# A change to a kernel

A Trainium2 kernel in raw Bass. Each change is traced through the code before it is run; then its result is given, and at the end why.

## The inputs

From the reference program:

~~~python
kernel_name = 'mk_adj_resnorm_d2_adj_r2_c0c3eb'
_drawn_inputs = setup_inputs
def setup_inputs(seed: int=0):
    np.random.seed(seed)
    _w = jnp.asarray
    def _rec_inputs():
        import jax
        import jax.numpy as jnp
        _gk = jax.random.key(seed)
        x = -8.776e-05 + 1 * jax.random.normal(jax.random.fold_in(_gk, 1), (4096, 128), jnp.float32)
        _a = jax.random.bernoulli(jax.random.fold_in(_gk, 2), 0.000976562, (4096, 4096))
        _a = jnp.logical_or(_a, jnp.eye(4096, dtype=bool))
        _af = _a.astype(jnp.float32)
        _af = _af * jax.random.uniform(jax.random.fold_in(_gk, 3), (4096, 4096), jnp.float32, 0.05, 1)
        adj = _af
        return (x, adj)
    x, adj = _rec_inputs()
    def _L0_gnn_setup():
        import jax, jax.numpy as jnp
        import numpy as np
        N = 10000
        D = 128
        F = 128
        K = F // 8
        key = jax.random.key(seed)
        k1, k2, k3, k4, k5 = jax.random.split(key, 5)
        h = jax.random.normal(k1, (N, D), dtype=jnp.float32)
        adj = jax.random.uniform(k2, (N, N), dtype=jnp.float32)
        W1 = jax.random.normal(k3, (D, K), dtype=jnp.float32) * 0.05
        W2 = jax.random.normal(k4, (K, D, F), dtype=jnp.float32) * 0.05
        b = jax.random.normal(k5, (K, F), dtype=jnp.float32) * 0.05
        return {'h': h, 'adj': adj, 'W1': W1, 'W2': W2, 'b': b}
    _L0_gnn_all = _L0_gnn_setup()
    _L0_gnn_in = {k: v for k, v in _L0_gnn_all.items() if k in ('W1', 'W2', 'b')}
    del _L0_gnn_all
    def _L1_gnn_setup():
        import jax, jax.numpy as jnp
        import numpy as np
        N = 4096
        D = 128
        CUTOFF = 1.0
        MU = 1.0
        SIGMA = 0.5
        def sensitivity(r, mu, sigma):
            return jnp.exp(-(1.0 / r - 1.0 / mu) ** 2 / (2.0 * sigma * sigma))
        key = jax.random.key(seed)
        k_z, k_d, k_w = jax.random.split(key, 3)
        z = jax.random.normal(k_z, (N, D), dtype=jnp.float32)
        dist_matrix = jax.random.uniform(k_d, (N, N), dtype=jnp.float32) * 2.0 + 0.05
        W = jax.random.normal(k_w, (D, D), dtype=jnp.float32)
        B = jnp.zeros((D,), dtype=jnp.float32)
        return {'z': z, 'dist_matrix': dist_matrix, 'W': W, 'B': B}
    _L1_gnn_all = _L1_gnn_setup()
    _L1_gnn_in = {k: v for k, v in _L1_gnn_all.items() if k in ('W', 'B')}
    del _L1_gnn_all
    return {'x': x, 'adj': adj, 'L0_gnn_W1': _L0_gnn_in['W1'], 'L0_gnn_W2': _L0_gnn_in['W2'], 'L0_gnn_b': _L0_gnn_in['b'], 'L1_gnn_W': _L1_gnn_in['W'], 'L1_gnn_B': _L1_gnn_in['B']}
def setup_inputs(seed=0):
    import zlib
    import numpy as np
    out = dict(_drawn_inputs(seed))
    spreads = {'L1_gnn_B': (0.0, 0.592)}
    factors = {}
    for name, (base, spread) in spreads.items():
        noise = np.random.default_rng([zlib.crc32(name.encode()), seed]).standard_normal(out[name].shape)
        drawn = base * np.exp(spread * noise) if base else spread * noise
        out[name] = jnp.asarray(drawn.astype(out[name].dtype))
    for name, factor in factors.items():
        out[name] = (out[name] * factor).astype(out[name].dtype)
    return out
~~~

## The kernel

This version passes the check below.

~~~python
from contextlib import ExitStack
import concourse.bass as bass
from concourse import mybir
F32 = mybir.dt.float32
F32R = mybir.dt.float32r
ALU = mybir.AluOpType
ACT = mybir.ActivationFunctionType
P = 128
CH = 4
BW = CH * P
EPS = 1e-5
TINY = 2.0 ** -60
SCALE_STEP = 0
ACT_ROUNDS = (0, 2, 4, 6)
VECTOR_SPLITS = (0, 1, 2, 3, 4, 5, 6, 7)
RING = 4
LAG = 3
LEAD = 1
SPLIT_LEAD = 3
ROW_LEAD = 5
COL_LEAD = 3
L1_BANKS = 4
EARLY = 5
TAIL_LAG = 2
MEAN_LAG = 1
SQUARE_LAG = 2
SCALE_LAG = 3
def at_least(engine, semaphore, count):
    if not isinstance(count, int) or count > 0:
        engine.wait_ge(semaphore, count)
def block_of(tensor, index):
    return tensor[:, bass.ds(index * BW, BW)]
def gnn_kernel(nc, adjT, xT, W1, W1T, W2, b0, W, B, outT):
    NB = adjT.shape[0]
    K = W1.shape[1]
    D = xT.shape[0]
    N = NB * BW
    KG = CH
    QUARTERS = K // KG
    HALF = CH // 2
    GROUPS = HALF * QUARTERS
    STEPS = HALF * (K + 1)
    FOLDS = HALF * (K.bit_length() - 1)
    assert D == P and xT.shape[1] == N and NB % RING == 0 and NB % 2 == 0
    with ExitStack() as ctx:
        def sb(name, shape, dt=F32, stack=ctx):
            return stack.enter_context(nc.sbuf_tensor(name, shape, dt))
        def psum(name, shape, stack=ctx):
            return stack.enter_context(nc.psum_tensor(name, shape, F32))
        def sem(name):
            return ctx.enter_context(nc.semaphore(name))
        x0_hi = sb("x0_hi", [P, NB * CH, P], F32R)
        x0_lo = sb("x0_lo", [P, NB * CH, P], F32R)
        sumT = sb("sumT", [P, N])
        row_in = sb("row_in", [P, RING, CH, BW])
        col_in = sb("col_in", [P, RING, CH, BW])
        wts = sb("wts", [P, RING, CH, BW])
        x_row = sb("x_row", [P, BW])
        W_sb = sb("W_sb", [P, P])
        W1_sb = sb("W1_sb", [P, K])
        W1T_sb = sb("W1T_sb", [K, P])
        b0_sb = sb("b0_sb", [K, P])
        W1b = sb("W1b", [P, P])
        B_sb = sb("B_sb", [P, CH, P])
        mean_w = sb("mean_w", [P, P])
        node = sb("node", [P, 2, CH, K])
        with ExitStack() as first:
            W2_hi = sb("W2_hi", [P, K, P], F32R, first)
            W2_lo = sb("W2_lo", [P, K, P], F32R, first)
            x_in = sb("x_in", [P, 2, BW], F32, first)
            x_hi = sb("x_hi", [P, 2, BW], F32R, first)
            x_lo = sb("x_lo", [P, 2, BW], F32R, first)
            x0_acc = sb("x0_acc", [P, 2, CH, P], F32, first)
            part_acc = sb("part_acc", [P, HALF, 2, P], F32, first)
            prods = sb("prods", [P, HALF, K, P], F32, first)
        adj_hi = sb("adj_hi", [P, 2, CH, BW], F32R)
        adj_lo = sb("adj_lo", [P, 2, CH, BW], F32R)
        y = sb("y", [P, BW])
        yc = sb("yc", [P, BW])
        sq = sb("sq", [P, BW])
        rstd = sb("rstd", [P, BW])
        x1T = sb("x1T", [P, BW])
        msg = sb("msg", [P, CH, P])
        W2_in = wts[:, 0, :, :].rearrange("p c (k f) -> p (c k) f", f=P)
        sq_f = [row_in[:, s, 0, :] for s in range(2)]
        rstd_f = [row_in[:, s, 1, :] for s in range(2)]
        acc_ps = psum("acc_ps", [P, BW])
        mean_ps = psum("mean_ps", [P, BW])
        node_ps = [acc_ps[:, 0:CH * K], mean_ps[:, 0:CH * K]]
        with ExitStack() as first:
            hw_ps = psum("hw_ps", [P, 2, 2, KG, P], first)
        l1_ps = psum("l1_ps", [P, L1_BANKS, BW])
        var_ps = psum("var_ps", [P, BW])
        msg_ps = psum("msg_ps", [P, CH, P])
        mean_f = [mean_ps[:, :], msg_ps[:, :, :].rearrange("p c f -> p (c f)")]
        var_f = [var_ps[:, :], acc_ps[:, :]]
        const_in = sem("const_in")
        w1_in = sem("w1_in")
        w2_in = sem("w2_in")
        x_in_sem = [sem(f"x_in_{s}") for s in range(2)]
        x_row_in = sem("x_row_in")
        row_tile_in = [sem(f"row_tile_in_{s}") for s in range(RING)]
        col_tile_in = [sem(f"col_tile_in_{s}") for s in range(RING)]
        mean_w_filled = sem("mean_w_filled")
        sum_cleared = sem("sum_cleared")
        w1b_made = sem("w1b_made")
        w1b_copied = sem("w1b_copied")
        w2_hi_made = sem("w2_hi_made")
        w2_lo_made = sem("w2_lo_made")
        x_hi_made = sem("x_hi_made")
        x_lo_made = sem("x_lo_made")
        node_made = sem("node_made")
        node_copied = sem("node_copied")
        hw_made = [sem(f"hw_made_{h}") for h in range(2)]
        prods_made = sem("prods_made")
        fold_step = sem("fold_step")
        sum_step = sem("sum_step")
        x0_hi_made = sem("x0_hi_made")
        x0_lo_made = sem("x0_lo_made")
        adj_hi_made = [sem(f"adj_hi_made_{s}") for s in range(2)]
        adj_lo_made = [sem(f"adj_lo_made_{s}") for s in range(2)]
        row_tile_done = sem("row_tile_done")
        acc_done = sem("acc_done")
        y_made = sem("y_made")
        mean_made = sem("mean_made")
        yc_made = sem("yc_made")
        sq_made = sem("sq_made")
        var_made = sem("var_made")
        ln_var_made = sem("ln_var_made")
        rstd_made = sem("rstd_made")
        x1_made = sem("x1_made")
        x1_added = sem("x1_added")
        msg_made = sem("msg_made")
        msg_copied = sem("msg_copied")
        ln_made = sem("ln_made")
        inv_made = sem("inv_made")
        square_made = sem("square_made")
        exp_made = sem("exp_made")
        wts_made = sem("wts_made")
        col_tile_done = sem("col_tile_done")
        sum_added = sem("sum_added")
        out_made = sem("out_made")
        out_stored = sem("out_stored")
        CONSTS = 4 * 16
        def row_tile_count(r, g):
            return 16 * (NB // RING * r + g // RING + 1)
        def numbered(c, u):
            return NB * c + u, u % RING, u % NB, c + u // NB
        def exists(r, g):
            return not isinstance(r, int) or 0 <= NB * r + g < NB * NB
        def is_early(c, u):
            return isinstance(c, int) and NB * c + u < RING
        def tail_tiles(g):
            if g == LAG - 2:
                return list(range(g - LAG, g - TAIL_LAG + 1))
            return [g - (LAG if g < LAG - 2 else TAIL_LAG)]
        def dve_steps(n):
            return KG * (n + 1) + (n + 1) // QUARTERS
        def lo_count(r, g):
            return NB // 2 * r + g // 2 + 1
        block = ctx.enter_context(nc.Block())
        @block.sync
        def _(sp):
            def load_row_tile(r, g):
                at_least(sp, adj_lo_made[g % 2], lo_count(r, g - RING))
                sp.dma_start(row_in[:, g % RING, :, :], adjT[r + g // NB, g % NB]).then_inc(row_tile_in[g % RING], 16)
            def load_col_tile(c, u):
                t, slot, j, col = numbered(c, u)
                at_least(sp, wts_made, t - RING + 1)
                sp.dma_start(col_in[:, slot, :, :], adjT[j, col]).then_inc(col_tile_in[slot], 16)
            def load_x_row(r):
                at_least(sp, y_made, r)
                sp.dma_start(x_row[:, :], block_of(xT, r)).then_inc(x_row_in, 16)
            def load_x(pair, s):
                g = pair * 2 + s
                at_least(sp, x_lo_made, g - 1)
                at_least(sp, node_made, g - 1)
                sp.dma_start(x_in[:, s, :], block_of(xT, g)).then_inc(x_in_sem[s], 16)
            sp.dma_start(W2_in, W2.rearrange("k c f -> c k f")).then_inc(w2_in, 16)
            load_x(0, 0)
            sp.dma_start(W1_sb[:, :], W1).then_inc(w1_in, 16)
            load_x(0, 1)
            sp.dma_start(W1T_sb[:, :], W1T).then_inc(const_in, 16)
            sp.dma_start(b0_sb[:, :], b0).then_inc(const_in, 16)
            sp.dma_start(W_sb[:, :], W).then_inc(const_in, 16)
            sp.dma_start(B_sb[:, :, :], B).then_inc(const_in, 16)
            load_x_row(0)
            for s in range(2):
                load_x(1, s)
            for g in range(RING):
                load_row_tile(0, g)
                load_col_tile(0, g)
            with sp.Fori(2, NB // 2) as pair:
                for s in range(2):
                    load_x(pair, s)
            for g in range(RING, ROW_LEAD):
                load_row_tile(0, g)
            def loads(r):
                if not isinstance(r, int) or 0 < r < NB:
                    load_x_row(r)
                for g in range(NB):
                    if exists(r, g + ROW_LEAD):
                        load_row_tile(r, g + ROW_LEAD)
                    if exists(r - 1, g + COL_LEAD) and not is_early(r - 1, g + COL_LEAD):
                        load_col_tile(r - 1, g + COL_LEAD)
            for r in (0, 1):
                loads(r)
            with sp.Fori(2, NB - 1) as r:
                loads(r)
            for r in (NB - 1, NB):
                loads(r)
            for j in range(NB):
                sp.wait_ge(out_made, j + 1)
                sp.dma_start(block_of(outT, j), block_of(sumT, j)).then_inc(out_stored, 16)
            sp.wait_ge(out_stored, 16 * NB)
        @block.tensor
        def _(pe):
            def node_product(pair, s):
                g = pair * 2 + s
                pe.wait_ge(x_in_sem[s], 16 * (pair + 1))
                at_least(pe, node_copied, g - 1)
                for c in range(CH):
                    mm = pe.matmul(node_ps[s][:, c * K:(c + 1) * K], x_in[:, s, c * P:(c + 1) * P], W1_sb[:, :],
                                   start=True, stop=True)
                mm.then_inc(node_made, 1)
            def hidden(pair, s):
                g = pair * 2 + s
                pe.wait_ge(x_lo_made, g + 1)
                for n in range(GROUPS):
                    for half in range(2):
                        c = HALF * half + n // QUARTERS
                        q = n % QUARTERS
                        if half == 0:
                            at_least(pe, sum_step, (g - int(n < 2)) * STEPS + dve_steps((n - 2) % GROUPS))
                        else:
                            at_least(pe, prods_made, g * GROUPS + n - 1)
                        out = hw_ps[:, half, n % 2, :, :]
                        nodes = slice(c * P, (c + 1) * P)
                        ks = slice(q * KG, (q + 1) * KG)
                        pe.matmul(out, x_hi[:, s, nodes], W2_hi[:, ks, :], start=True, stop=False)
                        pe.matmul(out, x_hi[:, s, nodes], W2_lo[:, ks, :], start=False, stop=False)
                        pe.matmul(out, x_lo[:, s, nodes], W2_hi[:, ks, :], start=False,
                                  stop=True).then_inc(hw_made[half], 1)
            def first_stage(pair, s):
                if not isinstance(pair, int) or pair * 2 + s + 1 < NB:
                    node_product(pair + s, 1 - s)
                hidden(pair, s)
            def row_tile(r, g):
                if g == 0:
                    at_least(pe, y_made, r)
                if isinstance(r, int) and r == 0:
                    pe.wait_ge(x0_lo_made, g + 1)
                pe.wait_ge(adj_lo_made[g % 2], lo_count(r, g))
                for c in range(CH):
                    k, s = g * CH + c, g % 2
                    pe.matmul(acc_ps[:, :], x0_hi[:, k, :], adj_hi[:, s, c, :], start=(g == 0 and c == 0), stop=False)
                    pe.matmul(acc_ps[:, :], x0_lo[:, k, :], adj_hi[:, s, c, :], start=False, stop=False)
                    mm = pe.matmul(acc_ps[:, :], x0_hi[:, k, :], adj_lo[:, s, c, :], start=False, stop=False)
                mm.then_inc(row_tile_done, 1)
            def node_bias(r):
                pe.wait_ge(x_row_in, 16 * (r + 1))
                if isinstance(r, int) and r == 0:
                    pe.wait_ge(w1b_copied, 1)
                pe.matmul(acc_ps[:, :], W1b[:, :], x_row[:, :], start=False, stop=True).then_inc(acc_done, 1)
            def mean(r):
                pe.wait_ge(y_made, r + 1)
                pe.matmul(mean_ps[:, :], mean_w[:, :], y[:, :], start=True, stop=True).then_inc(mean_made, 1)
            def variance(r):
                pe.wait_ge(sq_made, r + 1)
                pe.matmul(var_ps[:, :], mean_w[:, :], sq[:, :], start=True, stop=True).then_inc(var_made, 1)
            def messages(r):
                pe.wait_ge(x1_made, r + 1)
                for c in range(CH):
                    mm = pe.matmul(msg_ps[:, c, :], x1T[:, c * P:(c + 1) * P], W_sb[:, :], start=True, stop=True)
                mm.then_inc(msg_made, 1)
            def col_tile(c, u):
                t, slot, j, col = numbered(c, u)
                if j == 0:
                    pe.wait_ge(msg_copied, col + 1)
                at_least(pe, sum_added, t - L1_BANKS + 1)
                pe.wait_ge(wts_made, t + 1)
                for k in range(CH):
                    mm = pe.matmul(l1_ps[:, j % L1_BANKS, :], msg[:, k, :], wts[:, slot, k, :],
                                   start=(k == 0), stop=(k == CH - 1))
                mm.then_inc(col_tile_done, 1)
            def row(r):
                before = not isinstance(r, int) or r > 0
                for g in range(NB):
                    if before and g == LAG - 1:
                        messages(r - 1)
                    row_tile(r, g)
                    if g == NB - 1:
                        node_bias(r)
                    if exists(r - 1, g - LAG):
                        col_tile(r - 1, g - LAG)
                    if before and g == 0:
                        variance(r - 1)
                    if g == NB - 1:
                        mean(r)
            def tail(g):
                if g == LAG - 1:
                    messages(NB - 1)
                for u in tail_tiles(g):
                    if u < NB:
                        col_tile(NB - 1, u)
                if g == 0:
                    variance(NB - 1)
                i = g - TAIL_LAG - MEAN_LAG
                if 0 <= i < NB:
                    pe.wait_ge(sum_added, NB * (NB - 1) + i + 1)
                    pe.matmul(mean_f[i % 2], mean_w[:, :], block_of(sumT, i),
                              start=True, stop=True).then_inc(mean_made, 1)
                i = g - TAIL_LAG - SCALE_LAG
                if 0 <= i < NB:
                    pe.wait_ge(sq_made, NB + i + 1)
                    pe.matmul(var_f[i % 2], mean_w[:, :], sq_f[i % 2],
                              start=True, stop=True).then_inc(var_made, 1)
            pe.wait_ge(w1_in, 16)
            node_product(0, 0)
            pe.wait_ge(const_in, CONSTS)
            pe.matmul(var_ps[:, 0:P], W1T_sb[:, :], b0_sb[:, :], start=True, stop=True).then_inc(w1b_made, 1)
            pe.wait_ge(w2_lo_made, 1)
            for s in range(2):
                first_stage(0, s)
            with pe.Fori(1, NB // 2 - 1) as pair:
                for s in range(2):
                    first_stage(pair, s)
            for s in range(2):
                first_stage(NB // 2 - 1, s)
            pe.wait_ge(mean_w_filled, 1)
            for r in (0, 1):
                row(r)
            with pe.Fori(2, NB - 1) as r:
                row(r)
            row(NB - 1)
            for g in range(NB + TAIL_LAG + SCALE_LAG):
                tail(g)
        @block.scalar
        def _(act):
            def copy_node(g, s):
                act.wait_ge(node_made, g + 1)
                at_least(act, sum_step, (g - 1) * STEPS)
                at_least(act, prods_made, (g - 1) * GROUPS)
                act.activation(node[:, s, :, :], node_ps[s].rearrange("p (c k) -> p c k", k=K),
                               ACT.Copy).then_inc(node_copied, 1)
            def first_stage(pair, s):
                g = pair * 2 + s
                if not isinstance(pair, int) or g + 1 < NB:
                    copy_node(g + 1, 1 - s)
                act.wait_ge(node_copied, g + 1)
                for n in range(GROUPS):
                    c2, q = n // QUARTERS, n % QUARTERS
                    act.wait_ge(hw_made[1], g * GROUPS + n + 1)
                    if q == 0:
                        at_least(act, fold_step, (g - 1) * FOLDS + (c2 + 1) * FOLDS // HALF)
                    for kk in range(KG):
                        k = q * KG + kk
                        op = act.activation(prods[:, c2, k, :], hw_ps[:, 1, n % 2, kk, :], ACT.Copy,
                                            scale=node[:, s, HALF + c2, k:k + 1])
                    op.then_inc(prods_made, 1)
            def take_ln(c, u):
                t, slot, _, _ = numbered(c, u)
                act.wait_ge(col_tile_in[slot], 16 * (NB // RING * c + u // RING + 1))
                at_least(act, col_tile_done, t - RING + 1)
                act.activation(wts[:, slot, :, :], col_in[:, slot, :, :], ACT.Ln, bias=TINY).then_inc(ln_made, 1)
            def take_inverse(c, u):
                t, slot, _, _ = numbered(c, u)
                act.wait_ge(ln_made, t + 1)
                act.activation(wts[:, slot, :, :], wts[:, slot, :, :], ACT.Exp, scale=-1.0).then_inc(inv_made, 1)
            def take_exp(c, u):
                t, slot, _, _ = numbered(c, u)
                act.wait_ge(square_made, t + 1)
                act.activation(wts[:, slot, :, :], wts[:, slot, :, :], ACT.Exp, bias=-2.0,
                               scale=-2.0).then_inc(exp_made, 1)
            def round_adj(r, g):
                act.wait_ge(row_tile_in[g % RING], row_tile_count(r, g))
                at_least(act, row_tile_done, NB * r + g - 1)
                act.activation(adj_hi[:, g % 2, :, :], row_in[:, g % RING, :, :],
                               ACT.Copy).then_inc(adj_hi_made[g % 2], 1)
            def square(n, into, centred):
                act.wait_ge(yc_made, n + 1)
                act.activation(into, centred, ACT.Square).then_inc(sq_made, 1)
            def inverse_root(n, into, variance):
                act.wait_ge(var_made, n + 1)
                act.activation(into, variance, ACT.Ln, bias=EPS).then_inc(ln_var_made, 1)
                act.wait_ge(ln_var_made, n + 1)
                act.activation(into, into, ACT.Exp, scale=-0.5).then_inc(rstd_made, 1)
            act.preload_act_table_set("natural_log_exp_and_others")
            copy_node(0, 0)
            for s in range(2):
                first_stage(0, s)
            with act.Fori(1, NB // 2 - 1) as pair:
                for s in range(2):
                    first_stage(pair, s)
            for s in range(2):
                first_stage(NB // 2 - 1, s)
            for half in range(2):
                act.wait_ge(hw_made[half], NB * GROUPS)
            for g in range(SPLIT_LEAD):
                if g in ACT_ROUNDS:
                    round_adj(0, g)
            def row(r):
                before = not isinstance(r, int) or r > 0
                for g in range(NB):
                    c, u = (r - 1, g + LEAD) if before else (0, g + LEAD - EARLY)
                    starts = exists(c, u) and not (before and is_early(c, u))
                    if starts:
                        take_ln(c, u)
                    if before and g == 0:
                        inverse_root(r - 1, rstd[:, :], var_ps[:, :])
                    if starts:
                        take_inverse(c, u)
                    if g == NB - 1:
                        square(r, sq[:, :], yc[:, :])
                    if exists(c, u - 1) and not (before and is_early(c, u)):
                        take_exp(c, u - 1)
                    if exists(r, g + SPLIT_LEAD) and (g + SPLIT_LEAD) % NB in ACT_ROUNDS:
                        round_adj(r, g + SPLIT_LEAD)
            def tail(g):
                u = g + LEAD
                if u < NB:
                    take_ln(NB - 1, u)
                if g == 0:
                    inverse_root(NB - 1, rstd[:, :], var_ps[:, :])
                if u < NB:
                    take_inverse(NB - 1, u)
                if u - 1 < NB:
                    take_exp(NB - 1, u - 1)
                i = g - TAIL_LAG - SCALE_LAG
                if 0 <= i < NB:
                    inverse_root(NB + i, rstd_f[i % 2], var_f[i % 2])
            for r in (0, 1):
                row(r)
            with act.Fori(2, NB - 1) as r:
                row(r)
            row(NB - 1)
            for g in range(NB + TAIL_LAG + SCALE_LAG):
                tail(g)
        @block.vector
        def _(dve):
            def round_x(pair, s):
                g = pair * 2 + s
                dve.wait_ge(x_in_sem[s], 16 * (pair + 1))
                for half in range(2):
                    at_least(dve, hw_made[half], (g - 1) * GROUPS)
                dve.tensor_copy(x_hi[:, s, :], x_in[:, s, :]).then_inc(x_hi_made, 1)
                dve.wait_ge(x_hi_made, g + 1)
                dve.tensor_tensor(x_lo[:, s, :], x_in[:, s, :], x_hi[:, s, :], ALU.subtract).then_inc(x_lo_made, 1)
            def sum_over_k(g, s):
                dve.wait_ge(node_copied, g + 1)
                at_least(dve, x0_lo_made, g - 1)
                for n in range(GROUPS):
                    c, q = n // QUARTERS, n % QUARTERS
                    dve.wait_ge(hw_made[0], g * GROUPS + n + 1)
                    for kk in range(KG):
                        k = q * KG + kk
                        acc = part_acc[:, c, k % 2, :]
                        hw = hw_ps[:, 0, n % 2, kk, :]
                        scale = node[:, s, c, k:k + 1]
                        step = g * STEPS + c * (K + 1) + k
                        if k < 2:
                            dve.tensor_scalar(acc, hw, scale, None, ALU.mult).then_inc(sum_step, 1)
                        else:
                            dve.wait_ge(sum_step, step - 1)
                            dve.scalar_tensor_tensor(out=acc, in0=hw, scalar=scale, in1=acc, op0=ALU.mult,
                                                     op1=ALU.add).then_inc(sum_step, 1)
                    if q == QUARTERS - 1:
                        dve.wait_ge(sum_step, g * STEPS + c * (K + 1) + K)
                        dve.tensor_tensor(x0_acc[:, s, c, :], part_acc[:, c, 0, :], part_acc[:, c, 1, :],
                                          ALU.add).then_inc(sum_step, 1)
            def round_x0(g, s):
                dve.wait_ge(sum_step, (g + 1) * STEPS)
                dve.wait_ge(fold_step, (g + 1) * FOLDS)
                dve.tensor_copy(x0_hi[:, bass.ds(g * CH, CH), :], x0_acc[:, s, :, :]).then_inc(x0_hi_made, 1)
                dve.wait_ge(x0_hi_made, g + 1)
                dve.tensor_tensor(x0_lo[:, bass.ds(g * CH, CH), :], x0_acc[:, s, :, :],
                                  x0_hi[:, bass.ds(g * CH, CH), :], ALU.subtract).then_inc(x0_lo_made, 1)
            def first_stage(pair, s):
                g = pair * 2 + s
                if not isinstance(pair, int) or g + 1 < NB:
                    round_x(pair + s, 1 - s)
                sum_over_k(g, s)
                if not isinstance(pair, int) or g > 0:
                    round_x0(g - 1, 1 - s)
            def mask(c, u):
                t, slot, _, _ = numbered(c, u)
                dve.wait_ge(exp_made, t + 1)
                dve.scalar_tensor_tensor(out=wts[:, slot, :, :].rearrange("p c n -> p (c n)"),
                                         in0=col_in[:, slot, :, :].rearrange("p c n -> p (c n)"), scalar=1.0,
                                         in1=wts[:, slot, :, :].rearrange("p c n -> p (c n)"), op0=ALU.is_lt,
                                         op1=ALU.mult).then_inc(wts_made, 1)
            def take_square(c, u):
                t, slot, _, _ = numbered(c, u)
                dve.wait_ge(inv_made, t + 1)
                w = wts[:, slot, :, :].rearrange("p c n -> p (c n)")
                dve.scalar_tensor_tensor(out=w, in0=w, scalar=2.0, in1=w, op0=ALU.subtract,
                                         op1=ALU.mult).then_inc(square_made, 1)
            def round_adj(r, g):
                dve.wait_ge(row_tile_in[g % RING], row_tile_count(r, g))
                at_least(dve, row_tile_done, NB * r + g - 1)
                dve.tensor_copy(adj_hi[:, g % 2, :, :], row_in[:, g % RING, :, :]).then_inc(adj_hi_made[g % 2], 1)
            def split_adj(r, g):
                dve.wait_ge(adj_hi_made[g % 2], lo_count(r, g))
                dve.tensor_tensor(adj_lo[:, g % 2, :, :], row_in[:, g % RING, :, :], adj_hi[:, g % 2, :, :],
                                  ALU.subtract).then_inc(adj_lo_made[g % 2], 1)
            def residual(r):
                dve.wait_ge(acc_done, r + 1)
                dve.scalar_tensor_tensor(out=y[:, :], in0=acc_ps[:, :], scalar=0.0, in1=x_row[:, :], op0=ALU.max,
                                         op1=ALU.add).then_inc(y_made, 1)
            def centre(r):
                dve.wait_ge(mean_made, r + 1)
                dve.tensor_tensor(yc[:, :], y[:, :], mean_ps[:, :], ALU.subtract).then_inc(yc_made, 1)
            def scale_row(r):
                dve.wait_ge(rstd_made, r + 1)
                dve.tensor_tensor(x1T[:, :], yc[:, :], rstd[:, :], ALU.mult).then_inc(x1_made, 1)
                dve.wait_ge(x1_made, r + 1)
                if isinstance(r, int) and r == 0:
                    dve.wait_ge(sum_cleared, 1)
                at_least(dve, sum_added, r * NB + SCALE_STEP - LAG + 1)
                dve.tensor_tensor(block_of(sumT, r), block_of(sumT, r), x1T[:, :], ALU.add).then_inc(x1_added, 1)
            def copy_messages(r):
                dve.wait_ge(msg_made, r + 1)
                dve.tensor_tensor(msg[:, :, :], msg_ps[:, :, :], B_sb[:, :, :], ALU.add).then_inc(msg_copied, 1)
            def add_part(c, u):
                t, _, j, col = numbered(c, u)
                dve.wait_ge(col_tile_done, t + 1)
                if isinstance(c, int) and c == 0 and u == 0:
                    dve.wait_ge(sum_cleared, 1)
                at_least(dve, x1_added, c + int(u + LAG > SCALE_STEP))
                at_least(dve, sum_added, col * NB)
                dve.tensor_tensor(block_of(sumT, j), l1_ps[:, j % L1_BANKS, :], block_of(sumT, j),
                                  ALU.add).then_inc(sum_added, 1)
            dve.wait_ge(w2_in, 16)
            dve.tensor_copy(W2_hi[:, :, :], W2_in).then_inc(w2_hi_made, 1)
            round_x(0, 0)
            dve.wait_ge(w2_hi_made, 1)
            dve.tensor_tensor(W2_lo[:, :, :], W2_in, W2_hi[:, :, :], ALU.subtract).then_inc(w2_lo_made, 1)
            dve.wait_ge(w1b_made, 1)
            dve.tensor_copy(W1b[:, :], var_ps[:, 0:P]).then_inc(w1b_copied, 1)
            for s in range(2):
                first_stage(0, s)
            with dve.Fori(1, NB // 2 - 1) as pair:
                for s in range(2):
                    first_stage(pair, s)
            for s in range(2):
                first_stage(NB // 2 - 1, s)
            for half in range(2):
                dve.wait_ge(hw_made[half], NB * GROUPS)
            split_adj(0, 0)
            round_adj(0, 1)
            round_x0(NB - 1, 1)
            dve.wait_ge(x0_lo_made, NB)
            split_adj(0, 1)
            def row(r):
                before = not isinstance(r, int) or r > 0
                for g in range(NB):
                    c, u = (r - 1, g + LEAD) if before else (0, g + LEAD - EARLY)
                    if not before and g + 2 < NB and g + 2 in VECTOR_SPLITS:
                        split_adj(r, g + 2)
                    if exists(r - 1, g - LAG):
                        add_part(r - 1, g - LAG)
                    if before and g == LAG - 1:
                        copy_messages(r - 1)
                    if exists(c, u - 2) and not (before and is_early(c, u)):
                        mask(c, u - 2)
                    if g == NB - 1:
                        centre(r)
                    if exists(r, g + SPLIT_LEAD) and (g + SPLIT_LEAD) % NB not in ACT_ROUNDS:
                        round_adj(r, g + SPLIT_LEAD)
                    if g == NB - 2:
                        residual(r)
                    if before and g == SCALE_STEP:
                        scale_row(r - 1)
                    if exists(c, u) and not (before and is_early(c, u)):
                        take_square(c, u)
            def tail(g):
                def add_parts():
                    for u in tail_tiles(g):
                        if u < NB:
                            add_part(NB - 1, u)
                u = g + LEAD
                if u - 2 < NB:
                    mask(NB - 1, u - 2)
                i = g - TAIL_LAG - SQUARE_LAG
                if 0 <= i < NB:
                    dve.wait_ge(mean_made, NB + i + 1)
                    dve.tensor_tensor(block_of(sumT, i), block_of(sumT, i), mean_f[i % 2],
                                      ALU.subtract).then_inc(yc_made, 1)
                if g < TAIL_LAG:
                    add_parts()
                if g == SCALE_STEP:
                    scale_row(NB - 1)
                if g == TAIL_LAG - 1:
                    copy_messages(NB - 1)
                if u < NB:
                    take_square(NB - 1, u)
                if g >= TAIL_LAG:
                    add_parts()
                i = g - TAIL_LAG - SCALE_LAG
                if 0 <= i < NB:
                    dve.wait_ge(rstd_made, NB + i + 1)
                    dve.tensor_tensor(block_of(sumT, i), block_of(sumT, i), rstd_f[i % 2],
                                      ALU.mult).then_inc(out_made, 1)
            for r in (0, 1):
                row(r)
            with dve.Fori(2, NB - 1) as r:
                row(r)
            row(NB - 1)
            for g in range(NB + TAIL_LAG + SCALE_LAG):
                tail(g)
        @block.gpsimd
        def _(pool):
            def fold(g, s):
                at_least(pool, x0_lo_made, g - 1)
                step = g * FOLDS
                for c2 in range(HALF):
                    pool.wait_ge(prods_made, g * GROUPS + (c2 + 1) * QUARTERS)
                    left = K // 2
                    while left:
                        out = x0_acc[:, s, HALF + c2:HALF + c2 + 1, :] if left == 1 else prods[:, c2, 0:left, :]
                        if left < K // 2:
                            pool.wait_ge(fold_step, step)
                        pool.tensor_tensor(out, prods[:, c2, 0:left, :], prods[:, c2, left:2 * left, :],
                                           ALU.add).then_inc(fold_step, 1)
                        step = step + 1
                        left //= 2
            def first_stage(pair, s):
                g = pair * 2 + s
                fold(g, s)
            def split_adj(r, g):
                s = g % 2
                pool.wait_ge(adj_hi_made[s], lo_count(r, g))
                pool.tensor_tensor(adj_lo[:, s, :, :], row_in[:, g % RING, :, :], adj_hi[:, s, :, :],
                                   ALU.subtract).then_inc(adj_lo_made[s], 1)
            pool.memset(mean_w[:, :], 1.0 / D).then_inc(mean_w_filled, 1)
            pool.memset(sumT[:, :], 0.0).then_inc(sum_cleared, 1)
            for s in range(2):
                first_stage(0, s)
            with pool.Fori(1, NB // 2 - 1) as pair:
                for s in range(2):
                    first_stage(pair, s)
            for s in range(2):
                first_stage(NB // 2 - 1, s)
            for g in range(NB):
                if g not in VECTOR_SPLITS:
                    split_adj(0, g)
            with pool.Fori(1, NB) as r:
                for g in range(NB):
                    split_adj(r, g)
            for i in range(NB):
                pool.wait_ge(yc_made, NB + i + 1)
                pool.tensor_tensor(sq_f[i % 2], block_of(sumT, i), block_of(sumT, i), ALU.mult).then_inc(sq_made, 1)
def kernel(x, adj, L0_gnn_W1, L0_gnn_W2, L0_gnn_b, L1_gnn_W, L1_gnn_B):
    import numpy as np
    import concourse.bacc as bacc
    from concourse.bass_utils import run_bass_kernel_spmd
    x, adj, W1, W2, b0, W, B = (np.asarray(a) for a in (x, adj, L0_gnn_W1, L0_gnn_W2, L0_gnn_b, L1_gnn_W, L1_gnn_B))
    n, d = x.shape
    blocks = n // BW
    adjT = adj.reshape(blocks, BW, blocks, CH, P).transpose(0, 2, 4, 3, 1)
    arrays = {
        "adjT": adjT, "xT": x.T, "W1": W1, "W1T": W1.T, "W2": W2, "b0": b0, "W": W,
        "B": np.broadcast_to(B, (P, CH, d)),
    }
    arrays = {f"{name}_dram": np.ascontiguousarray(a) for name, a in arrays.items()}
    nc = bacc.Bacc("TRN2", target_bir_lowering=False, num_devices=1)
    args = [nc.dram_tensor(name, a.shape, mybir.dt.from_np(a.dtype), kind="ExternalInput").ap()
            for name, a in arrays.items()]
    outT = nc.dram_tensor("outT_dram", (d, n), F32, kind="ExternalOutput").ap()
    gnn_kernel(nc, *args, outT)
    result = run_bass_kernel_spmd(nc, [arrays], core_ids=[0])
    return np.ascontiguousarray(result.results[0]["outT_dram"].T)
~~~

## The check

Each version is built for the chip and then run in the instruction-level simulator with its race detector on. The run must end, and the outputs must be finite and agree with the reference within bounds. A version can fail by a data race, a semaphore race, a deadlock, NaN or inf, wrong values, a read of memory that it has not written, or a refusal by the build. The simulator fills memory that was never written with NaN and refuses most reads of bytes that still belong to an earlier tile. The race detector takes semaphore waits and drains, with what follows from them, as order. Queue order serves between TensorE's matmuls and transposes, except in the row-tile case below; on another engine it does not order a compute instruction's write after an earlier compute instruction's read, whatever the distance. It also counts as data races, when nothing orders them, two engines on one PSUM bank and 32-partition quadrant, reads included; two matmuls from different row tiles of one tiling mode into one bank and quadrant; and two Pool instructions in which different Q7 cores both read or both write the same 16 partitions, the cores being counted from each operand's start partition. A wait on an engine's compute instruction covers its earlier compute instructions. Most reads of SBUF or PSUM bytes last written under another tensor's name are refused, padding included.

## Change 1, to the kernel above

~~~diff
--- before.py
+++ after.py
@@ -21,6 +21,7 @@
 COL_LEAD = 3
 L1_BANKS = 4
 EARLY = 5
+HW_BANKS = (4, 2)
 TAIL_LAG = 2
 MEAN_LAG = 1
 SQUARE_LAG = 2
@@ -41,7 +42,7 @@
     GROUPS = HALF * QUARTERS
     STEPS = HALF * (K + 1)
     FOLDS = HALF * (K.bit_length() - 1)
-    assert D == P and xT.shape[1] == N and NB % RING == 0 and NB % 2 == 0
+    assert GROUPS % HW_BANKS[0] == 0 and GROUPS % HW_BANKS[1] == 0 and D == P and xT.shape[1] == N and NB % RING == 0 and NB % 2 == 0
     with ExitStack() as ctx:
         def sb(name, shape, dt=F32, stack=ctx):
             return stack.enter_context(nc.sbuf_tensor(name, shape, dt))
@@ -87,8 +88,9 @@
         acc_ps = psum("acc_ps", [P, BW])
         mean_ps = psum("mean_ps", [P, BW])
         node_ps = [acc_ps[:, 0:CH * K], mean_ps[:, 0:CH * K]]
+        w1b_ps = mean_ps[:, CH * K:CH * K + P]
         with ExitStack() as first:
-            hw_ps = psum("hw_ps", [P, 2, 2, KG, P], first)
+            hw_ps = [psum(f"hw_ps_{half}", [P, banks, KG, P], first) for half, banks in enumerate(HW_BANKS)]
         l1_ps = psum("l1_ps", [P, L1_BANKS, BW])
         var_ps = psum("var_ps", [P, BW])
         msg_ps = psum("msg_ps", [P, CH, P])
@@ -230,11 +232,12 @@
                     for half in range(2):
                         c = HALF * half + n // QUARTERS
                         q = n % QUARTERS
+                        banks = HW_BANKS[half]
                         if half == 0:
-                            at_least(pe, sum_step, (g - int(n < 2)) * STEPS + dve_steps((n - 2) % GROUPS))
+                            at_least(pe, sum_step, (g - int(n < banks)) * STEPS + dve_steps((n - banks) % GROUPS))
                         else:
-                            at_least(pe, prods_made, g * GROUPS + n - 1)
-                        out = hw_ps[:, half, n % 2, :, :]
+                            at_least(pe, prods_made, g * GROUPS + n + 1 - banks)
+                        out = hw_ps[half][:, n % banks, :, :]
                         nodes = slice(c * P, (c + 1) * P)
                         ks = slice(q * KG, (q + 1) * KG)
                         pe.matmul(out, x_hi[:, s, nodes], W2_hi[:, ks, :], start=True, stop=False)
@@ -259,8 +262,6 @@
                 mm.then_inc(row_tile_done, 1)
             def node_bias(r):
                 pe.wait_ge(x_row_in, 16 * (r + 1))
-                if isinstance(r, int) and r == 0:
-                    pe.wait_ge(w1b_copied, 1)
                 pe.matmul(acc_ps[:, :], W1b[:, :], x_row[:, :], start=False, stop=True).then_inc(acc_done, 1)
             def mean(r):
                 pe.wait_ge(y_made, r + 1)
@@ -318,8 +319,9 @@
             pe.wait_ge(w1_in, 16)
             node_product(0, 0)
             pe.wait_ge(const_in, CONSTS)
-            pe.matmul(var_ps[:, 0:P], W1T_sb[:, :], b0_sb[:, :], start=True, stop=True).then_inc(w1b_made, 1)
+            pe.matmul(w1b_ps, W1T_sb[:, :], b0_sb[:, :], start=True, stop=True).then_inc(w1b_made, 1)
             pe.wait_ge(w2_lo_made, 1)
+            pe.wait_ge(w1b_copied, 1)
             for s in range(2):
                 first_stage(0, s)
             with pe.Fori(1, NB // 2 - 1) as pair:
@@ -355,7 +357,7 @@
                         at_least(act, fold_step, (g - 1) * FOLDS + (c2 + 1) * FOLDS // HALF)
                     for kk in range(KG):
                         k = q * KG + kk
-                        op = act.activation(prods[:, c2, k, :], hw_ps[:, 1, n % 2, kk, :], ACT.Copy,
+                        op = act.activation(prods[:, c2, k, :], hw_ps[1][:, n % HW_BANKS[1], kk, :], ACT.Copy,
                                             scale=node[:, s, HALF + c2, k:k + 1])
                     op.then_inc(prods_made, 1)
             def take_ln(c, u):
@@ -455,7 +457,7 @@
                     for kk in range(KG):
                         k = q * KG + kk
                         acc = part_acc[:, c, k % 2, :]
-                        hw = hw_ps[:, 0, n % 2, kk, :]
+                        hw = hw_ps[0][:, n % HW_BANKS[0], kk, :]
                         scale = node[:, s, c, k:k + 1]
                         step = g * STEPS + c * (K + 1) + k
                         if k < 2:
@@ -536,7 +538,7 @@
             dve.wait_ge(w2_hi_made, 1)
             dve.tensor_tensor(W2_lo[:, :, :], W2_in, W2_hi[:, :, :], ALU.subtract).then_inc(w2_lo_made, 1)
             dve.wait_ge(w1b_made, 1)
-            dve.tensor_copy(W1b[:, :], var_ps[:, 0:P]).then_inc(w1b_copied, 1)
+            dve.tensor_copy(W1b[:, :], w1b_ps).then_inc(w1b_copied, 1)
             for s in range(2):
                 first_stage(0, s)
             with dve.Fori(1, NB // 2 - 1) as pair:
~~~

### Trace

1. The diff, hunk by hunk.
- `HW_BANKS = (4, 2)`: new constant.
- The assert adds `GROUPS % 4` and `GROUPS % 2`.
- `w1b_ps = mean_ps[:, CH*K:CH*K+P]` is a new view. `hw_ps` becomes two tensors, `hw_ps_0` [P,4,4,128] and `hw_ps_1` [P,2,4,128].
- `hidden`: the waits on `sum_step` and `prods_made` and the output slot use `banks`.
- `node_bias`: the wait `w1b_copied >= 1` is removed.
- PE prologue: the W1b matmul writes `w1b_ps`, and `pe.wait_ge(w1b_copied, 1)` is added before `first_stage`.
- ScalarE reads `hw_ps[1][:, n % 2]`.
- VectorE reads `hw_ps[0][:, n % 4]`.
- VectorE copies `W1b` from `w1b_ps`.

2. Constants. K=16, KG=4, QUARTERS=4, HALF=2, GROUPS=8, STEPS=34, NB=8. The assert holds: 8%4=0 and 8%2=0.

3. PSUM space. The Trainium skill, "PSUM — Partial Sum Buffer", gives 8 banks of 2 KiB per partition. Each slot of `hw_ps` is 4×128×4 = 2048 B, one bank. First stage: `acc_ps` 2048 + `mean_ps` 2048 + `hw_ps_0` 8192 + `hw_ps_1` 4096 = 16384 B, exactly the limit. After `first` closes: 2048 + 2048 + `l1_ps` 8192 + `var_ps` 2048 + `msg_ps` 2048 = 16384 B. Both fit. The allocator's code is not printed. In allocation order, banks are acc 0, mean 1, `hw_ps_0` 2–5, `hw_ps_1` 6–7, later `l1_ps` 2–5, `var_ps` 6, `msg_ps` 7. So `hw_ps_1` now shares bytes with `var_ps` and `msg_ps`, traced in step 8.

4. `w1b_ps`: columns 64–191 of bank 1, beside `node_ps[1]` in columns 0–63. The output is [128,128] fp32 inside one bank, contraction over 16 partitions; the operands are unchanged. Writer and reader both use the name `mean_ps`. The copy follows `dve.wait_ge(w1b_made, 1)`, and the matmul itself increments it. Can another engine touch bank 1 while VectorE reads it? The same page counts disjoint columns of a bank as colliding.
- `node_product(0, 0)` writes `node_ps[0]`, bank 0, and `copy_node(0, 0)` reads bank 0. Neither is bank 1.
- The next bank-1 access is `node_product(0, 1)` from `first_stage(0, 0)`, which comes after the new `pe.wait_ge(w1b_copied, 1)`.
- `copy_node(1, 1)` waits `node_made >= 2`, which that later matmul raises, so the ScalarE read also follows the copy.

The W1b matmul spans rows 0–15 while its neighbours span 128 rows. Could a row-tile conflict arise? The matmul before it targets bank 0. The matmul after it into bank 1 waits on `w1b_copied`, which follows `w1b_made`, so a semaphore chain orders the two. Its `start=True` clears bits only in bank 1, where no group is open.

5. Can the moved wait deadlock? Before `w1b_copied` VectorE needs `w2_in`, `x_in_sem[0] >= 16`, its own `x_hi_made` and `w2_hi_made`, and `w1b_made`. In `round_x(0, 0)` the `hw_made` counts are −8 and are skipped. PE raises `w1b_made` needing only `w1_in`, `x_in_sem[0]` and `const_in >= 64`. The SP DMAs behind those have no positive waits: `load_x(0, 1)` has g−1=0. No cycle forms. The removed wait in `node_bias` guarded the read of `W1b`; PE now passes the same wait earlier in its own stream, before any row.

6. Half 0, four banks. `dve_steps(n) = 4(n+1) + (n+1)//4` gives 4, 8, 12, 17, 21, 25, 29, 34 for n=0..7. In `sum_over_k`, group n increments `sum_step` four times, plus once for the add when q=3. After group 3 the count is 16+1=17 and after group 7 it is 34=STEPS, in agreement.
- g=0, n=0..3: −34 + {21, 25, 29, 34} = −13, −9, −5, 0, all skipped. Banks 2–5 are first written here; `var_ps` no longer holds W1b, and no earlier access is pending.
- g=0, n=4: waits 4, the last read of group 0, slot 0. n=7: waits 17, covering group 3, slot 3.
- g=1, n=0: 0+21 = 21, group 4 of g=0, slot 4%4=0. n=3: 34, group 7, slot 3.
- g=4, n=1: 102+25 = 127, group 5 of g=3, slot 1. n=6: 136+12 = 148, group 2 of g=4, slot 2.
- g=7, n=7: 238+17 = 255, below the final 272.

Each wait names the previous reader of the same slot. The increment sits on the reading instruction, or for q=3 on the add after it, and a wait on it covers earlier VectorE instructions. Inside `Fori`, `n` and `banks` are Python ints, so the expression keeps the form it had. The reader waits `hw_made[0] >= 8g+n+1` and uses `n % 4`, matching the writer's slot. PE, at most four groups ahead, writes a bank different from the one under read.

7. Does the wider lead remove an order that other buffers relied on?
- `x_hi`/`x_lo` slot reuse: `round_x` waits both `hw_made[half] >= (g-1)*8`, its own explicit guard.
- `node` slot: `copy_node` waits `sum_step >= (g-1)*34` and `prods_made`, independent of PE.
- `node_ps`: `node_product` waits `node_copied >= g-1`.
- Deadlock: half-0 waits are only lower than before, since they name groups further back, so no new cycle comes from them.

Half 1: `g*8 + n + 1 - 2` equals the old `g*8 + n - 1`, and the slot stays `n % 2`; g=0, n=2 waits 1, and g=7, n=7 waits 62.

8. Bank reuse after the first stage. Who last reads `hw_ps_1` (banks 6, 7) and `hw_ps_0` (2–5), and what orders the next writers?
- `row_tile(0, g)` waits `x0_lo_made >= g+1`; g=7 waits 8.
- `round_x0(7, 1)` waits `sum_step >= 272` and `fold_step >= 64` before raising it. The folds of g=7 wait `prods_made >= 60` and `>= 64`, so `fold_step` 64 follows every ScalarE read of `hw_ps_1`. `sum_step` 272 covers every VectorE read of `hw_ps_0`.
- First write of `var_ps` is `variance(0)` in row 1 at g=0. First write of `msg_ps` is `messages(0)` at g=2 of row 1. First write of `l1_ps` is `col_tile(0, 0)` at g=3 of row 1. All come after `row_tile(0, 7)` on PE.
- Each starts with `start=True` and writes the full extent that is later read: `var_ps` 512 columns, `msg_ps` four chunks of 128, one `l1_ps` bank. No read meets bytes under a `hw_ps` name.
- `mean(0)` overwrites all of bank 1 with `start=True`, long after `w1b_copied`, so the leftover W1b columns are gone before `centre(0)` reads.

9. Values. Each hidden group begins with `start=True` in its own bank and accumulates three matmuls; only the slot differs. W1b is the same product from another location, copied before `node_product(0, 1)` touches the bank.

10. Weighing. No fault was found. The riskiest new access is the VectorE read of `w1b_ps` in bank 1 against the PE write and ScalarE read of `node_ps[1]`, closed by `pe.wait_ge(w1b_copied, 1)` before `first_stage(0, 0)`. Next is the reuse of banks 6–7, closed by `x0_lo_made >= 8`. The residual risk is the exactly full PSUM allocation, which sums to 16384 B. The version is expected to pass.

Verdict before the run: it passes the check (chance of passing: 90 in 100).

### Result

The version passed the check.

## Why change 1 passed

A near version failed with a data race:

~~~text
PsumBankConflict: PSUM bank conflict (core 0): PE WRITE(mean_ps) and the earlier DVE READ(mean_ps) both use PSUM bank 1, partitions 0-31, and nothing orders them: the earlier instruction is DVE instruction #5 and engine PE is only synchronized with DVE instructions through #4.
Prior Instruction I-2360 : DVE TensorCopy wait:S[w1b_made]>=1 out=[dt.float32@W1b_set:[[128, 128], [1, 128]]] in=[dt.float32@mean_ps_set+64:[[512, 128], [1, 128]]]  update:S[w1b_copied]++1
[cut]
~~~

From that version to this one:

~~~diff
--- before.py
+++ after.py
@@ -263,6 +263,4 @@
             def node_bias(r):
                 pe.wait_ge(x_row_in, 16 * (r + 1))
-                if isinstance(r, int) and r == 0:
-                    pe.wait_ge(w1b_copied, 1)
                 pe.matmul(acc_ps[:, :], W1b[:, :], x_row[:, :], start=False, stop=True).then_inc(acc_done, 1)
             def mean(r):
@@ -324,4 +322,5 @@
             pe.matmul(w1b_ps, W1T_sb[:, :], b0_sb[:, :], start=True, stop=True).then_inc(w1b_made, 1)
             pe.wait_ge(w2_lo_made, 1)
+            pe.wait_ge(w1b_copied, 1)
             for s in range(2):
                 first_stage(0, s)
~~~

The change moves the W1b product out of `var_ps`, whose bank, by allocation order, `hw_ps_1` now covers, into `w1b_ps = mean_ps[:, CH * K:CH * K + P]`, columns 64–191 of bank 1. `node_ps[1]` is columns 0–63 of that bank. The Trainium skill, "PSUM — Partial Sum Buffer", states that two engines on one bank and quadrant collide even at disjoint columns, so VectorE's `dve.tensor_copy(W1b[:, :], w1b_ps)` must end before TensorE next writes bank 1. That next write is `node_product(0, 1)`, first in `first_stage(0, 0)`. `pe.wait_ge(w1b_copied, 1)`, placed before that loop, orders the two, and orders ScalarE's `copy_node` read through `node_made`.

The near version kept the wait in `node_bias`, reached only in row 0. Its message names the copy, I-2360, reading `mean_ps_set+64` in bank 1, as DVE instruction #5, with PE synchronized through #4. That count fits the code: `W2_hi` copy, the two `round_x(0, 0)` instructions, the `W2_lo` subtract that raises `w2_lo_made`, then the copy. The PE write is cut from the message; by the code it is a matmul of `node_product(0, 1)`, the only PE writer of `mean_ps` between the W1b product and PE's first wait on `sum_step`, which covers the copy. In the original kernel the copy read `var_ps`, a bank no first-stage matmul wrote, so the late wait sufficed. The message and the skill page agree; the pass is a simulator result, and a chip run is not run.

The trace in hindsight. Step 4 decided it: it found `w1b_ps` sharing bank 1 with `node_ps[1]` and named `pe.wait_ge(w1b_copied, 1)` as the closing line, the line whose absence the near version's message reports. Step 3's bank numbers rested on an allocator that is not printed; the message confirms `mean_ps` in bank 1, and the pass settles the doubt of step 10 that 16384 B of PSUM builds. The numbers for banks 2–7, used in steps 6 and 8, stay inferred from allocation order.

To carry over. When a matmul output moves into spare columns of a PSUM bank that another view uses, find the next access to that bank and quadrant by each other engine and check that a wait that covers the evacuating copy (on it, on a later compute instruction of its engine, or through another engine's wait) comes before it. A wait placed only before the reader of the SBUF copy can come too late.
